# A change to a kernel

A Trainium2 kernel in Tile for eight cores. Each change is traced through the code before it is run; then its result is given, and at the end why.

## The inputs

From the reference program:

~~~python
kernel_name = 'mk_recurrent_d1_jaxref_r4_c27aff'
~~~

The reference program's inputs, by name, type and shape, before any split over the cores:

~~~text
L0_attn_hidden_states: bfloat16 [2, 2048, 1024]
L0_attn_w_qkv: bfloat16 [1536, 1024]
L0_attn_b_qkv: bfloat16 [1536]
L0_attn_w_dense: bfloat16 [1024, 1024]
L0_attn_b_dense: bfloat16 [1024]
L0_ffn_W: bfloat16 [1024, 1024]
L0_ffn_b: bfloat16 [1024]
L0_ffn_A: bfloat16 [1024, 32]
L0_ffn_Bmat: bfloat16 [32, 1024]
L0_ffn_LiMEs: bfloat16 [8, 32]
~~~

## The kernel

This version passes the check below. Lines that stand in the diff are not repeated here, as marked.

~~~python
import numpy as np
import ml_dtypes
import concourse.tile as tile
import concourse.bass as bass
from concourse import mybir
A = mybir.AluOpType
F = mybir.ActivationFunctionType
BF = mybir.dt.bfloat16
F32 = mybir.dt.float32
PSUM = bass.MemoryType.PSUM
X = mybir.AxisListType.X
GROUPS = [list(range(8))]
S = 2048
CH = 256
def input_shard_spec():
    return {
        "L0_attn_w_qkv": (("core_b", "hbm"), None),
        "L0_attn_b_qkv": (("core_b", "hbm"),),
    }
def _consts():
    d = np.arange(0, 32, 2, dtype=np.float32) / 32
    inv = 1.0 / (np.float32(1000000.0) ** d)
    fr = np.outer(np.arange(S, dtype=np.float32), inv)
    emb = np.concatenate([fr, fr], -1).T
    cos = np.tile(np.cos(emb), (4, 1))
    sin = np.tile(np.sin(emb), (4, 1))
    eye = np.eye(128, dtype=np.float32)
    rot32 = np.zeros((32, 32), np.float32)
    for m in range(32):
        if m < 16:
            rot32[m + 16, m] = -1.0
        else:
            rot32[m - 16, m] = 1.0
    rot = np.kron(np.eye(4, dtype=np.float32), rot32)
    reps = []
    for g in range(2):
        r = np.zeros((128, 128), np.float32)
        p = np.zeros((128, 128), np.float32)
# ... lines 39 to 47 stand in the diff
    segs.append((q0, 0, 128, 0, True))
    segs.append((q0, 128, 128, 0, False))
    segs.append((q0 + 1, 128, 128, 0, True))
    lo = max(0, 2 * c - 6)
    for j in range(lo, 2 * c):
        segs.append((j, 0, 256, 0, False))
    if c >= 4:
        j = 2 * c - 7
        segs.append((j, 0, 128, 0, False))
        segs.append((j, 128, 128 if c in (5, 7) else 64, 64, False))
        segs.append((j - 1, 0, 64, 64, False))
        if c >= 6:
            segs.append((3, 0, 256, 64, False))
    return segs
def _slots(c):
    slots, cur, used = [], [], 0
    for kt, q, n, p0, tri in _segments(c):
        while n:
            take = min(n, 512 - used)
            cur.append((kt, q, take, p0, tri, used))
            used += take
            q += take
            n -= take
            if used == 512:
                slots.append((cur, used))
                cur, used = [], 0
# ... lines 74 to 79 stand in the diff
    wqkv, bqkv = ins["L0_attn_w_qkv"], ins["L0_attn_b_qkv"]
    wd, bd = ins["L0_attn_w_dense"], ins["L0_attn_b_dense"]
    W, b, Am, Bm, Li = (ins["L0_ffn_" + k] for k in ("W", "b", "A", "Bmat", "LiMEs"))
    out = outs[0]
    mats_np, cs_np = _consts()
    mats_d = nc.inline_tensor(mats_np, name="mats_c")
# ... lines 86 to 91 stand in the diff
        P2 = st.enter_context(tc.tile_pool(name="p2", bufs=2))
        P3 = st.enter_context(tc.tile_pool(name="p3", bufs=3))
        PP = st.enter_context(tc.tile_pool(name="pp", bufs=6))
# ... lines 95 to 225 stand in the diff
        LiT = P1.tile([32, 8], BF, name="LiT")
        LiS = P1.tile([8, 32], BF, name="LiS")
        Baug = P1.tile([33, 1024], BF, name="Baug")
        bdr = P1.tile([1, 1024], BF, name="bdr")
# ... lines 230 to 259 stand in the diff
                    nc.tensor.matmul(ph[:, 0:8], lhsT=xa[:, k, 128 * u : 128 * u + 128, 1], rhs=AW[:, k, 32:40], start=(k == 0), stop=False)
# ... lines 261 to 278 stand in the diff
            nc.vector.tensor_reduce(m2[:], pm[:], axis=X, op=A.max)
            nc.vector.tensor_scalar(m2[:], m2[:], 1e-6, None, op0=A.max)
            r2 = P1.tile([2, 1], F32, name="r2")
# ... lines 282 to 289 stand in the diff
            nc.vector.tensor_copy(sc2[:], pb[:])
            lg = P1.tile([128, 2, 8], F32, name="lg")
            nc.vector.tensor_scalar(lg[:], hs[:, :, 0, :], sc2[:, 0:1], None, op0=A.mult)
            nc.vector.scalar_tensor_tensor(lg[:], hs[:, :, 1, :], sc2[:, 1:2], lg[:], op0=A.mult, op1=A.add)
            m8 = P1.tile([128, 2, 8], F32, name="m8")
# ... lines 295 to 300 stand in the diff
            nc.vector.tensor_tensor(lg[:], lg[:], sm[:].to_broadcast([128, 2, 8]), op=A.mult)
            for u in range(2):
# ... lines 303 to 308 stand in the diff
            nc.vector.tensor_tensor(mk[:], mk[:], lg[:], op=A.mult)
            nc.vector.tensor_reduce(sm[:], mk[:], axis=X, op=A.add)
            nc.vector.tensor_scalar(sm[:], sm[:], 1e-9, None, op0=A.add)
# ... lines 312 to 390 stand in the diff
~~~

## The check

Each version is built for the chip and then run in the instruction-level simulator with its race detector on. The run must end, and the outputs must be finite and agree with the reference within bounds. A version can fail by a data race, a semaphore race, a deadlock, NaN or inf, wrong values, a read of memory that it has not written, or a refusal by the build. The simulator fills memory that was never written with NaN and refuses most reads of bytes that still belong to an earlier tile. Tile gives a tile its slot at its first write; tiles of one tag take their slots in the order in which the code first writes them, while other ready work may be reordered; a deadlock over slots is found when the kernel is built.

## Change 1, to the kernel above

~~~diff
--- before.py
+++ after.py
@@ -39,9 +39,11 @@
         r[32 * g : 32 * g + 32] = np.tile(np.eye(32, dtype=np.float32), (1, 4))
         p[32 * g : 32 * g + 32] = np.tile(rot32, (1, 4))
         reps += [r, p]
-    mats = np.concatenate([eye, rot] + reps, 1)
+    neg = np.zeros((128, 33), np.float32)
+    neg[:, [0, 1, 32]] = -1.0
+    mats = np.concatenate([eye, rot] + reps + [neg], 1)
     bf = ml_dtypes.bfloat16
-    return mats.astype(bf), np.concatenate([cos, sin], 1).astype(bf)
+    return mats.astype(bf), np.stack([cos, sin], 1).astype(bf)
 def _segments(c):
     segs = []
     q0 = 2 * c
@@ -74,6 +76,32 @@
     if cur:
         slots.append((cur, used))
     return slots
+class _Fill:
+    def __init__(self):
+        self.q = []
+        self.now = 0
+    def add(self, gen, ready=0):
+        e = [gen, ready]
+        self.q.append(e)
+        return e
+    def _step(self, e):
+        r = next(e[0], None)
+        if r is None:
+            self.q.remove(e)
+            return 0.0
+        if isinstance(r, tuple):
+            e[1] = self.now + r[1]
+            return 0.0
+        return r
+    def pull(self, budget):
+        while budget > 0:
+            e = next((e for e in self.q if e[1] <= self.now), None)
+            if e is None:
+                return
+            budget -= self._step(e)
+    def drain(self, e):
+        while e in self.q:
+            self._step(e)
 def kernel(tc, ins, outs):
     nc = tc.nc
     x = ins["L0_attn_hidden_states"]
@@ -86,6 +114,7 @@
     cs_d = nc.inline_tensor(cs_np, name="cossin_c")
     pid = nc.sync.partition_id()
     bq_i = pid // 4
+    ET = mybir.EngineType
     from contextlib import ExitStack
     with ExitStack() as st:
         P1 = st.enter_context(tc.tile_pool(name="p1", bufs=1))
@@ -95,131 +124,18 @@
         ps_s = st.enter_context(tc.tile_pool(name="ps_s", bufs=2, space=PSUM))
         ps_c = st.enter_context(tc.tile_pool(name="ps_c", bufs=2, space=PSUM))
         ps_m = st.enter_context(tc.tile_pool(name="ps_m", bufs=2, space=PSUM))
-        mats = P1.tile([128, 768], BF, name="mats")
-        nc.scalar.dma_start(mats[:], mats_d[:, :])
+        st.enter_context(tc.manual_schedule(engines={ET.PE, ET.Activation, ET.SP}))
+        mats = P1.tile([128, 801], BF, name="mats")
         eye, rot = mats[:, 0:128], mats[:, 128:256]
         rep = [(mats[:, 256 + 256 * g : 384 + 256 * g], mats[:, 384 + 256 * g : 512 + 256 * g]) for g in range(2)]
+        neg = mats[:, 768:801]
         wqT = P1.tile([128, 8, 384], BF, name="wqT")
-        nc.sync.dma_start_transpose(wqT[:], wqkv[:, :])
-        cs = P1.tile([128, 2 * S], BF, name="cs")
-        nc.scalar.dma_start(cs[:], cs_d[:, :])
-        bq = P1.tile([128, 2], F32, name="bq")
-        bkv = P1.tile([128, 1], F32, name="bkv")
-        bq_b = P1.tile([128, 2], BF, name="bq_b")
-        bkv_b = P1.tile([128, 1], BF, name="bkv_b")
-        for g in range(2):
-            o = g * 192
-            nc.scalar.dma_start(bq_b[:, g : g + 1], bqkv[o : o + 128].unsqueeze(1))
-            nc.scalar.dma_start(bkv_b[32 * g : 32 * g + 32, :], bqkv[o + 128 : o + 160].unsqueeze(1))
-            nc.scalar.dma_start(bkv_b[64 + 32 * g : 96 + 32 * g, :], bqkv[o + 160 : o + 192].unsqueeze(1))
-        nc.gpsimd.tensor_copy(bq[:], bq_b[:])
-        nc.gpsimd.tensor_copy(bkv[:], bkv_b[:])
         wkv = P1.tile([128, 8, 4, 32], BF, name="wkv")
-        wv4 = wqT[:].rearrange("p k (g c) -> p k g c", g=2)
-        nc.gpsimd.tensor_copy(wkv[:, :, 0:2, :], wv4[:, :, :, 128:160])
-        nc.gpsimd.tensor_copy(wkv[:, :, 2:4, :], wv4[:, :, :, 160:192])
-        ones = P1.tile([128, 128], BF, name="ones")
-        nc.gpsimd.memset(ones[:], 1.0)
-        mhalf = P1.tile([128, 4], F32, name="mhalf")
-        nc.gpsimd.memset(mhalf[:], -0.5)
+        wrow = P1.tile([33, 384], BF, name="wrow")
         QT = [P1.tile([128, S], BF, name=f"QT{g}") for g in range(2)]
         KT = [P1.tile([128, S], BF, name=f"KT{g}") for g in range(2)]
         V = P1.tile([128, 16, 64], BF, name="V")
         xoT = P1.tile([128, 8, 512], BF, name="xoT")
-        def layernorm(xt, n, dst):
-            stt = P3.tile([128, 2, 2, 6], F32, name="stt", tag="stt")
-            mv = P3.tile([128, 2, 2], F32, name="mv", tag="mv")
-            rs = P3.tile([128, 2, 1], F32, name="rs", tag="rs")
-            for i in range(n):
-                for k in range(2):
-                    nc.vector.bn_stats(stt[:, i, k, :], xt[:, i, 512 * k : 512 * k + 512])
-                nc.vector.bn_aggr(mv[:, i, :], stt[:, i, :, :])
-            nc.gpsimd.tensor_scalar(rs[:, 0:n, :], mv[:, 0:n, 1:2], 1e-5, None, op0=A.add)
-            nc.gpsimd.tensor_tensor(rs[:, 0:n, :], rs[:, 0:n, :], mhalf[:, 0:n].unsqueeze(2), op=A.pow)
-            for i in range(n):
-                xn = P3.tile([128, 1024], BF, name="xn", tag="xn")
-                nc.vector.tensor_scalar(xn[:], xt[:, i, :], mv[:, i, 0:1], rs[:, i, :], op0=A.subtract, op1=A.mult)
-                nc.sync.dma_start_transpose(dst[:, :, 128 * i : 128 * i + 128], xn[:])
-        def prep(t):
-            xnT = P2.tile([128, 8, 512], BF, name="xnT", tag="xnT")
-            for u in range(2):
-                r0 = 512 * t + 256 * u
-                xt = P3.tile([128, 2, 1024], BF, name="xt", tag="xt")
-                nc.sync.dma_start(xt[:], x[bass.ds(bq_i, 1), r0 : r0 + 256, :].rearrange("o (n p) d -> p (o n) d", p=128))
-                layernorm(xt, 2, xnT[:, :, 256 * u : 256 * u + 256])
-            tok = slice(512 * t, 512 * t + 512)
-            cos, sin = cs[:, 512 * t : 512 * t + 512], cs[:, S + 512 * t : S + 512 * t + 512]
-            pk = ps_m.tile([128, 512], F32, name="pk", tag="m")
-            for k in range(8):
-                nc.tensor.matmul(pk[:], lhsT=wkv[:, k, :, :].rearrange("p a c -> p (a c)"), rhs=xnT[:, k, :], start=(k == 0), stop=(k == 7))
-            tk = P2.tile([64, 2, 512], BF, name="tk", tag="tk")
-            vT = P2.tile([128, 512], BF, name="vT", tag="vT")
-            nc.vector.scalar_tensor_tensor(tk[:, 0, :], pk[0:64, :], bkv[0:64, :], cos[0:64, :], op0=A.add, op1=A.mult)
-            nc.vector.scalar_tensor_tensor(tk[:, 1, :], pk[0:64, :], bkv[0:64, :], sin[0:64, :], op0=A.add, op1=A.mult)
-            nc.vector.tensor_scalar(vT[64:128, :], pk[64:128, :], bkv[64:128, :], None, op0=A.add)
-            for g in range(2):
-                pr = ps_m.tile([128, 512], F32, name="pr", tag="m")
-                nc.tensor.matmul(pr[:], lhsT=rep[g][0][0:64, :], rhs=tk[:, 0, :], start=True, stop=False)
-                nc.tensor.matmul(pr[:], lhsT=rep[g][1][0:64, :], rhs=tk[:, 1, :], start=False, stop=True)
-                nc.scalar.copy(KT[g][:, tok], pr[:])
-            pv = ps_m.tile([128, 4, 64], BF, name="pv", tag="m")
-            for i in range(4):
-                nc.tensor.transpose(pv[:, i, :], vT[64:128, 128 * i : 128 * i + 128], eye[64:128, 64:128])
-            nc.vector.tensor_copy(V[:, 4 * t : 4 * t + 4, :], pv[:])
-            for g in range(2):
-                pq = ps_m.tile([128, 512], F32, name="pq", tag="m")
-                for k in range(8):
-                    nc.tensor.matmul(pq[:], lhsT=wqT[:, k, 192 * g : 192 * g + 128], rhs=xnT[:, k, :], start=(k == 0), stop=(k == 7))
-                tq = P2.tile([128, 2, 512], BF, name="tq", tag="tq")
-                nc.vector.scalar_tensor_tensor(tq[:, 0, :], pq[:], bq[:, g : g + 1], cos, op0=A.add, op1=A.mult)
-                nc.vector.scalar_tensor_tensor(tq[:, 1, :], pq[:], bq[:, g : g + 1], sin, op0=A.add, op1=A.mult)
-                p2 = ps_m.tile([128, 512], F32, name="p2", tag="m")
-                nc.tensor.matmul(p2[:], lhsT=eye, rhs=tq[:, 0, :], start=True, stop=False)
-                nc.tensor.matmul(p2[:], lhsT=rot, rhs=tq[:, 1, :], start=False, stop=True)
-                nc.vector.tensor_copy(QT[g][:, tok], p2[:])
-        rall = P1.tile([128, 16, 8], F32, name="rall")
-        def attention(c, g, dst):
-            cd = ps_c.tile([128, 512], F32, name="cd", tag="cd")
-            slots = _slots(c)
-            for si, (pieces, w) in enumerate(slots):
-                Ps = []
-                for hp in range(2):
-                    sc = ps_s.tile([128, 2, 512], F32, name="sc", tag="sc")
-                    for kt, q, n, p0, tri, col in pieces:
-                        for hh in range(2):
-                            h = 2 * hp + hh
-                            r = slice(32 * h, 32 * h + 32)
-                            nc.tensor.matmul(sc[:, hh, col : col + n], lhsT=KT[g][r, 128 * kt : 128 * kt + 128],
-                                             rhs=QT[g][r, CH * c + q : CH * c + q + n], start=True, stop=True, tile_position=(32 * h, 0))
-                    P = PP.tile([128, 2, 512], BF, name="P", tag="P")
-                    nc.scalar.activation(P[:, :, 0:w], sc[:, :, 0:w], F.Exp, scale=1.0 / 32)
-                    for kt, q, n, p0, tri, col in pieces:
-                        if tri:
-                            nc.gpsimd.affine_select(P[:, :, col : col + n], P[:, :, col : col + n], [[0, 2], [1, n]], A.is_ge, 0.0, base=0, channel_multiplier=-1)
-                    Ps.append(P)
-                for pi, (kt, q, n, p0, tri, col) in enumerate(pieces):
-                    first = si == 0 and pi == 0
-                    last = si == len(slots) - 1 and pi == len(pieces) - 1
-                    for which in range(2):
-                        for h in range(4):
-                            lhsT = V[p0:128, kt, 32 * g : 32 * g + 32] if which == 0 else ones[p0:128, 0:32]
-                            nc.tensor.matmul(cd[32 * h : 32 * h + 32, 256 * which + q : 256 * which + q + n], lhsT=lhsT,
-                                             rhs=Ps[h // 2][p0:128, h % 2, col : col + n], start=(first and which == 0), stop=(last and which == 1),
-                                             tile_position=(p0, 32 * h), skip_group_check=True)
-            T = P2.tile([128, 256], F32, name="T", tag="T")
-            R = rall[:, 2 * c + g, :]
-            RT = P2.tile([128, 256], F32, name="RT", tag="RT")
-            nc.vector.transpose(T[:], cd[:, 256:512])
-            nc.vector.reciprocal(R, T[:].rearrange("p (b j) -> p b j", j=32)[:, :, 0])
-            nc.vector.transpose(RT[:].rearrange("p (b j) -> p b j", j=32), R.unsqueeze(2).to_broadcast([128, 8, 32]))
-            nc.vector.tensor_tensor(dst, cd[:, 0:256].rearrange("p (s t) -> p s t", t=64), RT[:].rearrange("p (s t) -> p s t", t=64), op=A.mult)
-        xo = P1.tile([128, 4, 1024], BF, name="xo")
-        def own_ln():
-            for i in range(4):
-                for bb in range(2):
-                    nc.sync.dma_start(xo[64 * bb : 64 * bb + 64, i, :], x[bb, bass.ds(pid * 64 + 512 * i, 64), :])
-            for u in range(2):
-                layernorm(xo[:, 2 * u : 2 * u + 2, :], 2, xoT[:, :, 256 * u : 256 * u + 256])
         WT = P1.tile([128, 8, 1024], BF, name="WT")
         wdT = P1.tile([128, 8, 1024], BF, name="wdT")
         AW = P1.tile([128, 8, 40], BF, name="AW")
@@ -230,30 +146,200 @@
         b8 = P1.tile([1, 8], BF, name="b8")
         zpT = P1.tile([33, 512], BF, name="zpT")
         zT = P1.tile([32, 512], BF, name="zT")
-        u_t = P1.tile([128, 4, 1024], BF, name="u_t")
-        def weights():
-            nc.sync.dma_start_transpose(WT[:], W[:, :])
-            nc.sync.dma_start_transpose(wdT[:], wd[:, :])
-            nc.scalar.dma_start(AW[:, :, 0:32], Am[:, :].rearrange("(k p) r -> p k r", p=128))
+        u_t = P1.tile([128, 8, 512], BF, name="u_t")
+        xres = P1.tile([128, 8, 512], BF, name="xres")
+        xo = {}
+        ones = P1.tile([128, 128], BF, name="ones")
+        mhalf = P1.tile([128, 4], F32, name="mhalf")
+        rall = P1.tile([128, 16, 8], F32, name="rall")
+        mxs = P1.tile([128, 8, 2], F32, name="mxs")
+        UNITS = [(0, 256), (256, 256), (512, 512), (1024, 512), (1536, 512)]
+        nu = len(UNITS)
+        stb = [P1.tile([128, n // 128, 33], BF, name=f"stb{i}") for i, (r, n) in enumerate(UNITS)]
+        cst = {}
+        xt = {}
+        def load_x(u):
+            r0, n = UNITS[u]
+            xt[u] = []
+            for r in range(r0, r0 + n, 256):
+                t_ = P3.tile([128, 2, 1024], BF, name="xt", tag="xt")
+                nc.sync.dma_start(t_[:], x[bass.ds(bq_i, 1), r : r + 256, :].rearrange("o (n p) d -> p (o n) d", p=128))
+                xt[u] += [t_[:, 0, :], t_[:, 1, :]]
+        xTs = {}
+        def load_xT(u):
+            r0, n = UNITS[u]
+            xTs[u] = P3.tile([128, 8, 512], BF, name="xT", tag="xT")[:, :, 0:n]
+            nc.sync.dma_start_transpose(xTs[u], x[bass.ds(bq_i, 1), r0 : r0 + n, :].rearrange("o t d -> (o t) d"))
+        def load_cs(u, eng):
+            r0, n = UNITS[u]
+            cst[u] = P3.tile([128, 2, 512], BF, name="cst", tag="cst")[:, :, 0:n]
+            eng.dma_start(cst[u], cs_d[:, :, r0 : r0 + n])
+        load_x(0)
+        nc.sync.dma_start_transpose(wqT[:], wqkv[:, :])
+        nc.scalar.dma_start(mats[:], mats_d[:, :])
+        load_xT(0)
+        load_cs(0, nc.scalar)
+        bq2 = bqkv[:].rearrange("(o g c) -> o g c", o=1, g=2)
+        nc.gpsimd.memset(wrow[:], 0.0)
+        nc.scalar.dma_start(wrow[2:3, 0:256].rearrange("p (g c) -> p g c", g=2), bq2[:, :, 0:128])
+        nc.scalar.dma_start(wrow[2:3, 256:384].rearrange("p (a g c) -> p a g c", a=2, g=2)[:, 0], bq2[:, :, 128:160])
+        nc.scalar.dma_start(wrow[2:3, 256:384].rearrange("p (a g c) -> p a g c", a=2, g=2)[:, 1], bq2[:, :, 160:192])
+        load_x(1)
+        load_xT(1)
+        load_cs(1, nc.sync)
+        load_x(2)
+        load_xT(2)
+        load_cs(2, nc.sync)
+        for s_ in stb:
+            nc.gpsimd.memset(s_[:], 0.0)
+        nc.gpsimd.memset(ones[:], 1.0)
+        nc.gpsimd.memset(mhalf[:], -0.5)
+        nc.gpsimd.memset(zpT[32:33, :], 1.0)
+        wv4 = wqT[:].rearrange("p k (g c) -> p k g c", g=2)
+        nc.vector.tensor_copy(wkv[:, :, 0:2, :], wv4[:, :, :, 128:160])
+        nc.vector.tensor_copy(wkv[:, :, 2:4, :], wv4[:, :, :, 160:192])
+        psum = ps_m.tile([128, 512], F32, name="pws", tag="m")
+        for k in range(8):
+            nc.tensor.matmul(psum[0:33, 0:256], lhsT=neg, rhs=wv4[:, k, :, 0:128], start=(k == 0), stop=False, skip_group_check=True)
+        for k in range(8):
+            nc.tensor.matmul(psum[0:33, 256:384], lhsT=neg, rhs=wkv[:, k, :, :].rearrange("p a c -> p (a c)"), start=False, stop=(k == 7), skip_group_check=True)
+        whi = P1.tile([33, 384], BF, name="whi")
+        nc.scalar.copy(wrow[0:2, :], psum[0:2, 0:384])
+        nc.scalar.copy(whi[32:33, :], psum[32:33, 0:384])
+        nc.vector.tensor_tensor(wrow[32:33, :], psum[32:33, 0:384], whi[32:33, :], op=A.subtract)
+        rstd = [P1.tile([128, n // 128], F32, name=f"rs{i}") for i, (r, n) in enumerate(UNITS)]
+        rsb = [P1.tile([128, n // 128], BF, name=f"rsb{i}") for i, (r, n) in enumerate(UNITS)]
+        def ln_stats(src, mv):
+            stt = P3.tile([128, 2, 6], F32, name="stt", tag="stt")
+            for k in range(2):
+                nc.vector.bn_stats(stt[:, k, :], src[:, 512 * k : 512 * k + 512])
+            nc.vector.bn_aggr(mv, stt[:])
+        def stats(u):
+            nt = UNITS[u][1] // 128
+            E = nc.vector if u == 0 else nc.gpsimd
+            mv = P3.tile([128, 4, 2], F32, name="mv", tag="mv")
+            ve = P3.tile([128, 4], F32, name="ve", tag="ve")
+            for i in range(nt):
+                ln_stats(xt[u][i], mv[:, i, :])
+                yield 0.3
+            s_, v = stb[u], ve[:, 0:nt]
+            E.tensor_scalar(v, mv[:, 0:nt, 1], 1e-5, None, op0=A.add)
+            nc.gpsimd.tensor_tensor(rstd[u][:], v, mhalf[:, 0:nt], op=A.pow)
+            E.tensor_copy(s_[:, :, 0], mv[:, 0:nt, 0])
+            E.tensor_copy(s_[:, :, 32], mv[:, 0:nt, 0])
+            E.tensor_tensor(s_[:, :, 1], mv[:, 0:nt, 0], s_[:, :, 0], op=A.subtract)
+            E.tensor_copy(rsb[u][:], rstd[u][:])
+            E.tensor_tensor(s_[:, :, 2], v, rstd[u][:], op=A.mult)
+        def prep(u):
+            r0, n = UNITS[u]
+            nt = n // 128
+            tok = slice(r0, r0 + n)
+            first = u == 0
+            fsm = n / 2400.0
+            pt = ps_m.tile([128, 2, 512], BF, name="pt", tag="m")
+            for i in range(nt):
+                nc.tensor.transpose(pt[0:33, 0, 128 * i : 128 * i + 128], stb[u][:, i, :], eye)
+                nc.tensor.transpose(pt[:, 1, 128 * i : 128 * i + 128], rsb[u][:, i : i + 1].to_broadcast([128, 128]), eye)
+            yield 0.06 * nt * 2
+            rows = P2.tile([33, 512], BF, name="rows", tag="rows")
+            rB = P2.tile([128, 512], BF, name="rB", tag="rB")
+            crs = P2.tile([128, 2, 512], BF, name="crs", tag="crs")
+            (nc.scalar.copy if first else nc.vector.tensor_copy)(rows[:, 0:n], pt[0:33, 0, 0:n])
+            nc.vector.tensor_copy(rB[:, 0:n], pt[:, 1, 0:n])
+            E = nc.vector if u < 2 else nc.gpsimd
+            for a in range(2):
+                E.tensor_tensor(crs[:, a, 0:n], cst[u][:, a, :], rB[:, 0:n], op=A.mult)
+            cos, sin = crs[:, 0, 0:n], crs[:, 1, 0:n]
+            pk = ps_m.tile([128, 512], F32, name="pk", tag="m")[:, 0:n]
+            for k in range(8):
+                nc.tensor.matmul(pk, lhsT=wkv[:, k, :, :].rearrange("p a c -> p (a c)"), rhs=xTs[u][:, k, :], start=(k == 0), stop=False)
+                yield fsm
+            nc.tensor.matmul(pk, lhsT=wrow[:, 256:384], rhs=rows[:, 0:n], start=False, stop=True)
+            yield fsm
+            tk = P2.tile([64, 2, 512], BF, name="tk", tag="tk")
+            vT = P1.tile([128, 512], BF, name="vT", tag="vT")
+            nc.vector.tensor_tensor(tk[:, 0, 0:n], pk[0:64, :], cos[0:64, :], op=A.mult)
+            nc.vector.tensor_tensor(tk[:, 1, 0:n], pk[0:64, :], sin[0:64, :], op=A.mult)
+            (nc.scalar.copy if first else nc.vector.tensor_copy)(vT[64:128, 0:n], pk[64:128, :])
+            pqs = {}
+            def q_proj(g):
+                pq = ps_m.tile([128, 512], F32, name="pq", tag="m")[:, 0:n]
+                for k in range(8):
+                    nc.tensor.matmul(pq, lhsT=wqT[:, k, 192 * g : 192 * g + 128], rhs=xTs[u][:, k, :], start=(k == 0), stop=False)
+                    yield fsm
+                nc.tensor.matmul(pq, lhsT=wrow[:, 128 * g : 128 * g + 128], rhs=rows[:, 0:n], start=False, stop=True)
+                yield fsm
+                tq = P2.tile([128, 2, 512], BF, name="tq", tag="tq")
+                nc.vector.tensor_tensor(tq[:, 1, 0:n], pq, sin, op=A.mult)
+                nc.vector.tensor_tensor(tq[:, 0, 0:n], pq, cos, op=A.mult)
+                pqs[g] = tq
+            def k_rep(g):
+                pr = ps_m.tile([128, 512], F32, name="pr", tag="m")[:, 0:n]
+                nc.tensor.matmul(pr, lhsT=rep[g][0][0:64, :], rhs=tk[:, 0, 0:n], start=True, stop=False)
+                nc.tensor.matmul(pr, lhsT=rep[g][1][0:64, :], rhs=tk[:, 1, 0:n], start=False, stop=True)
+                (nc.scalar.copy if first else nc.vector.tensor_copy)(KT[g][:, tok], pr)
+                return 2 * fsm
+            def q_rot(g):
+                p2 = ps_m.tile([128, 512], F32, name="p2", tag="m")[:, 0:n]
+                nc.tensor.matmul(p2, lhsT=rot, rhs=pqs[g][:, 1, 0:n], start=True, stop=True)
+                nc.vector.tensor_tensor(QT[g][:, tok], p2, pqs[g][:, 0, 0:n], op=A.add)
+                return fsm
+            def v_tr():
+                pv = ps_m.tile([128, 4, 64], BF, name="pv", tag="m")
+                for i in range(nt):
+                    nc.tensor.transpose(pv[:, i, :], vT[64:128, 128 * i : 128 * i + 128], eye[64:128, 64:128])
+                nc.vector.tensor_tensor(V[:, r0 // 128 : r0 // 128 + nt, :], pv[:, 0:nt, :], rstd[u][:].unsqueeze(2).to_broadcast([128, nt, 64]), op=A.mult)
+                return 0.05 * nt
+            yield from q_proj(0)
+            yield k_rep(0)
+            yield q_rot(0)
+            yield from q_proj(1)
+            yield k_rep(1)
+            yield q_rot(1)
+            yield v_tr()
+        def own_ln(i):
+            mv = P3.tile([128, 4, 2], F32, name="mv", tag="mv")
+            rs = P3.tile([128, 1], F32, name="rso", tag="rso")
+            ln_stats(xo[i], mv[:, 0, :])
+            nc.gpsimd.tensor_scalar(rs[:], mv[:, 0, 1:2], 1e-5, None, op0=A.add)
+            nc.gpsimd.tensor_tensor(rs[:], rs[:], mhalf[:, 0:1], op=A.pow)
+            xn = P2.tile([128, 1024], BF, name="xn", tag="xn")
+            nc.vector.tensor_scalar(xn[:], xo[i][:], mv[:, 0, 0:1], rs[:], op0=A.subtract, op1=A.mult)
+            nc.sync.dma_start_transpose(xoT[:, :, 128 * i : 128 * i + 128], xn[:])
+        def load_own():
+            for bb in range(2):
+                for h in range(2):
+                    src = x[bb, 1024 * h : 1024 * h + 1024, :].rearrange("(c s t) d -> s c t d", s=8, t=32)[bass.ds(pid, 1)]
+                    xo[2 * bb + h] = P2.tile([128, 1024], BF, name="xo", tag="xo")
+                    nc.sync.dma_start(xo[2 * bb + h][:], src.rearrange("s c t d -> (s c) t d"))
+        def load_res():
+            for bb in range(2):
+                for o in range(2):
+                    j = 32 * (2 * bb + o)
+                    src = x[bb, :, 512 * o : 512 * o + 512].rearrange("(c s t) d -> s t c d", s=8, t=32)[bass.ds(pid, 1)]
+                    nc.sync.dma_start(xres[j : j + 32, :, :], src.rearrange("s t c d -> (s t) c d"))
+        def load_small():
+            nc.sync.dma_start(AW[:, :, 0:32], Am[:, :].rearrange("(k p) r -> p k r", p=128))
+            nc.sync.dma_start(LiS[:], Li[:, :])
+            nc.sync.dma_start(Baug[0:32, :], Bm[:, :])
+            nc.sync.dma_start(Baug[32:33, :], b[:].unsqueeze(0))
+            nc.sync.dma_start(bdr[:], bd[:].unsqueeze(0))
+            nc.sync.dma_start(b8[:], b[0:8].unsqueeze(0))
+            nc.gpsimd.tensor_scalar(Baug[0:32, :], Baug[0:32, :], 0.5, None, op0=A.mult)
+        def router():
             nc.gpsimd.tensor_copy(AW[:, :, 32:40], WT[:, :, 0:8])
-            nc.scalar.dma_start(LiS[:], Li[:, :])
-            nc.scalar.dma_start(Baug[0:32, :], Bm[:, :])
-            nc.scalar.dma_start(Baug[32:33, :], b[:].unsqueeze(0))
-            nc.gpsimd.tensor_scalar(Baug[0:32, :], Baug[0:32, :], 0.5, None, op0=A.mult)
-            nc.scalar.dma_start(bdr[:], bd[:].unsqueeze(0))
-            nc.scalar.dma_start(b8[:], b[0:8].unsqueeze(0))
-            nc.gpsimd.memset(zpT[32:33, :], 1.0)
             pl = ps_m.tile([32, 8], BF, name="pl", tag="m")
             nc.tensor.transpose(pl[:], LiS[:], eye[0:8, 0:8])
             nc.vector.tensor_copy(LiT[:], pl[:])
-        def router():
             pz = ps_m.tile([32, 512], F32, name="pz", tag="m")
             for k in range(8):
                 nc.tensor.matmul(pz[:], lhsT=AW[:, k, 0:32], rhs=xoT[:, k, :], start=(k == 0), stop=(k == 7))
+                yield 0.22
             nc.vector.tensor_copy(zT[:], pz[:])
             xa = xoT[:].rearrange("p k (a two) -> p k a two", two=2)
             za = zT[:].rearrange("p (a two) -> p a two", two=2)
             hs = P1.tile([128, 2, 2, 8], F32, name="hs")
+            yield ("wait", 1)
             for u in range(2):
                 ph = ps_m.tile([128, 16], F32, name="ph", tag="m")
                 for k in range(8):
@@ -261,18 +347,21 @@
                 nc.tensor.matmul(ph[:, 0:8], lhsT=ones[0:1, :], rhs=b8[:], start=False, stop=True)
                 nc.tensor.matmul(ph[:, 8:16], lhsT=za[:, 128 * u : 128 * u + 128, 1], rhs=LiT[:], start=True, stop=True)
                 nc.vector.tensor_copy(hs[:, u, :, :].rearrange("p a e -> p (a e)"), ph[:])
+                yield 0.4
             mx = P1.tile([128, 2], F32, name="mx")
             for a in range(2):
                 nc.vector.tensor_reduce(mx[:, a : a + 1], hs[:, :, a, :], axis=mybir.AxisListType.XY, op=A.max, apply_absolute_value=True)
-            mxs = P1.tile([128, 8, 2], F32, name="mxs")
             with tc.collective(replica_groups=GROUPS, shared_outs=[mxs[:]], sems=1) as cc:
                 (recv,) = cc.sems
                 n = cc.remote_dma_broadcast_einops(mxs[:], mx[:], remote_sem=recv, repeat="R p f -> S p R f")
                 cc.wait_inc(recv, n, acquire=[mxs[:]])
+            yield ("wait", 4)
             mg = P1.tile([128, 2], F32, name="mg")
             nc.vector.tensor_reduce(mg[:], mxs[:].rearrange("p r a -> p a r"), axis=X, op=A.max)
             eyef = P1.tile([128, 128], F32, name="eyef")
             nc.gpsimd.tensor_copy(eyef[:], eye)
+            onef = P1.tile([2, 128], F32, name="onef")
+            nc.gpsimd.memset(onef[:], 1.0)
             pm = ps_m.tile([2, 128], F32, name="pm", tag="m")
             nc.tensor.transpose(pm[:], mg[:], eyef[:])
             m2 = P1.tile([2, 1], F32, name="m2")
@@ -282,8 +371,7 @@
             nc.vector.reciprocal(r2[:], m2[:])
             dg = P1.tile([2, 2], F32, name="dg")
             nc.vector.tensor_scalar(dg[:], eyef[0:2, 0:2], r2[:], 0.5, op0=A.mult, op1=A.mult)
-            onef = P1.tile([2, 128], F32, name="onef")
-            nc.gpsimd.memset(onef[:], 1.0)
+            yield ("wait", 1)
             pb = ps_m.tile([128, 2], F32, name="pb", tag="m")
             nc.tensor.matmul(pb[:], lhsT=onef[:], rhs=dg[:], start=True, stop=True)
             sc2 = P1.tile([128, 2], F32, name="sc2")
@@ -295,6 +383,7 @@
             sm = P1.tile([128, 2, 1], F32, name="sm")
             nc.vector.tensor_reduce(sm[:], lg[:], axis=X, op=A.max)
             nc.vector.tensor_tensor(lg[:], lg[:], sm[:].to_broadcast([128, 2, 8]), op=A.subtract)
+            yield ("wait", 1)
             nc.scalar.activation(lg[:], lg[:], F.Exp)
             nc.vector.tensor_reduce(sm[:], lg[:], axis=X, op=A.add)
             nc.vector.reciprocal(sm[:], sm[:])
@@ -303,6 +392,7 @@
                 nc.vector.max(m8[:, u, :], lg[:, u, :])
             mk = P1.tile([128, 2, 8], F32, name="mk")
             nc.vector.tensor_tensor(mk[:], lg[:], m8[:, :, 1:2].to_broadcast([128, 2, 8]), op=A.subtract)
+            yield ("wait", 1)
             nc.scalar.activation(mk[:], mk[:], F.Exp, scale=-2.0)
             nc.vector.tensor_scalar(mk[:], mk[:], 1.0, None, op0=A.add)
             nc.vector.reciprocal(mk[:], mk[:])
@@ -312,79 +402,186 @@
             nc.vector.reciprocal(sm[:], sm[:])
             wb = P1.tile([128, 2, 8], BF, name="wb")
             nc.vector.tensor_tensor(wb[:], mk[:], sm[:].to_broadcast([128, 2, 8]), op=A.mult)
+            yield ("wait", 1)
             pw = ps_m.tile([8, 2, 128], BF, name="pw", tag="m")
             for u in range(2):
                 nc.tensor.transpose(pw[:, u, :], wb[:, u, :], eye)
             wT = P1.tile([8, 256], BF, name="wT")
             nc.vector.tensor_copy(wT[:], pw[:].rearrange("p u a -> p (u a)"))
+            yield ("wait", 1)
             pp = ps_m.tile([32, 256], F32, name="pp", tag="m")
             nc.tensor.matmul(pp[:], lhsT=LiS[:], rhs=wT[:], start=True, stop=True)
             nc.vector.tensor_tensor(zpT[0:32, :].rearrange("p (a two) -> p a two", two=2), za,
                                     pp[:].unsqueeze(2).to_broadcast([32, 256, 2]), op=A.mult)
-        def gate(i):
-            for o in range(2):
-                pg = ps_m.tile([128, 512], F32, name="pg", tag="m")
-                oc = slice(512 * o, 512 * o + 512)
-                for k in range(8):
-                    nc.tensor.matmul(pg[:], lhsT=xoT[:, k, 128 * i : 128 * i + 128], rhs=WT[:, k, oc], start=(k == 0), stop=False)
-                nc.tensor.matmul(pg[:], lhsT=zpT[:, 128 * i : 128 * i + 128], rhs=Baug[:, oc], start=False, stop=True)
-                th = P2.tile([128, 512], F32, name="th", tag="th")
-                nc.scalar.activation(th[:], pg[:], F.Tanh, scale=0.5)
-                nc.vector.scalar_tensor_tensor(u_t[:, i, oc], th[:], 1.0, pg[:], op0=A.add, op1=A.mult)
-        sends = {}
-        def finish(i):
-            snd = sends[i]
-            rcv = P2.tile([128, 8, 2, 64], BF, name="rcv", tag="rcv")
+            yield ("wait", 1)
+        TILES4 = [(bb, o, 32 * (2 * bb + o), slice(512 * o, 512 * o + 512)) for bb in range(2) for o in range(2)]
+        def gate(c):
+            pg = ps_m.tile([128, 512], F32, name="pg", tag="m")
+            for k in range(9):
+                for bb, o, j, oc in TILES4:
+                    tk_ = slice(256 * bb + 32 * c, 256 * bb + 32 * c + 32)
+                    lhsT, rhs = (xoT[:, k, tk_], WT[:, k, oc]) if k < 8 else (zpT[:, tk_], Baug[:, oc])
+                    nc.tensor.matmul(pg[j : j + 32, :], lhsT=lhsT, rhs=rhs, start=(k == 0), stop=(k == 8), tile_position=(0, j), skip_group_check=True)
+                yield 0.22
+            th = P2.tile([128, 512], F32, name="th", tag="th")
+            yield ("wait", 1)
+            nc.scalar.activation(th[:], pg[:], F.Tanh, scale=0.5)
+            nc.vector.scalar_tensor_tensor(u_t[:, c, :], th[:], 1.0, pg[:], op0=A.add, op1=A.mult)
+        sends, recvs = {}, {}
+        def exchange(c):
+            snd = sends[c]
+            rcv = P2.tile([128, 8, 2, 32], BF, name="rcv", tag="rcv")
             with tc.collective(replica_groups=GROUPS, shared_outs=[rcv[:]], sems=1) as cc:
                 (recv,) = cc.sems
                 n = cc.remote_dma_broadcast_einops(rcv[:].rearrange("p r g t -> p r (g t)"), snd[:].rearrange("p s g t -> p (s g t)"),
                                                    remote_sem=recv, rearrange="R p (S c) -> S p R c")
                 cc.wait_inc(recv, n, acquire=[rcv[:]])
-            for o in range(2):
-                oc = slice(512 * o, 512 * o + 512)
-                pd = ps_m.tile([128, 512], F32, name="pd", tag="m")
-                nc.tensor.matmul(pd[:], lhsT=ones[0:1, :], rhs=bdr[:, oc], start=True, stop=False, skip_group_check=True)
-                for k in range(8):
-                    for bb in range(2):
-                        nc.tensor.matmul(pd[64 * bb : 64 * bb + 64, :], lhsT=rcv[:, 4 * bb + k // 2, k % 2, :], rhs=wdT[:, k, oc],
-                                         start=False, stop=(k == 7), tile_position=(0, 64 * bb), skip_group_check=True)
-                tf = P2.tile([128, 512], F32, name="tf", tag="tf")
-                ot = P2.tile([128, 512], BF, name="ot", tag="ot")
-                nc.vector.scalar_tensor_tensor(tf[:], pd[:], 0.5, u_t[:, i, oc], op0=A.mult, op1=A.mult)
-                nc.vector.tensor_tensor(ot[:], tf[:], xo[:, i, oc], op=A.add)
-                og = P2.tile([128, 8, 512], BF, name="og", tag="og")
-                with tc.collective(replica_groups=GROUPS, shared_outs=[og[:]], sems=1) as cc:
-                    (recv,) = cc.sems
-                    n = cc.remote_dma_broadcast_einops(og[:], ot[:], remote_sem=recv, repeat="R p f -> S p R f")
-                    cc.wait_inc(recv, n, acquire=[og[:]])
-                for bb in range(2):
-                    (nc.sync if bb else nc.scalar).dma_start(out[bb, 512 * i : 512 * i + 512, oc].rearrange("(r t) d -> t r d", t=64), og[64 * bb : 64 * bb + 64, :, :])
-        def att(c):
-            if c % 2 == 0:
-                sends[c // 2] = P2.tile([128, 8, 2, 64], BF, name="snd", tag="snd")
+            recvs[c] = rcv
+        def finish(c):
+            rcv = recvs[c]
+            pd = ps_m.tile([128, 512], F32, name="pd", tag="m")
+            for bb, o, j, oc in TILES4:
+                nc.tensor.matmul(pd[j : j + 32, :], lhsT=ones[0:1, 0:32], rhs=bdr[:, oc], start=True, stop=False, tile_position=(0, j), skip_group_check=True)
+            yield 0.22
+            for k in range(8):
+                for bb, o, j, oc in TILES4:
+                    nc.tensor.matmul(pd[j : j + 32, :], lhsT=rcv[:, 4 * bb + k // 2, k % 2, :], rhs=wdT[:, k, oc],
+                                     start=False, stop=(k == 7), tile_position=(0, j), skip_group_check=True)
+                yield 0.22
+            tf = P1.tile([128, 512], F32, name="tf", tag="tf")
+            ot = P2.tile([128, 512], BF, name="ot", tag="ot")
+            nc.vector.scalar_tensor_tensor(tf[:], pd[:], 0.5, u_t[:, c, :], op0=A.mult, op1=A.mult)
+            (nc.vector if c == 7 else nc.gpsimd).tensor_tensor(ot[:], tf[:], xres[:, c, :], op=A.add)
+            og = P2.tile([128, 8, 512], BF, name="og", tag="og")
+            with tc.collective(replica_groups=GROUPS, shared_outs=[og[:]], sems=1) as cc:
+                (recv,) = cc.sems
+                n = cc.remote_dma_broadcast_einops(og[:], ot[:], remote_sem=recv, repeat="R p f -> S p R f")
+                cc.wait_inc(recv, n, acquire=[og[:]])
+            for bb, o, j, oc in TILES4:
+                nc.sync.dma_start(out[bb, CH * c : CH * c + CH, oc].rearrange("(r t) d -> t r d", t=32), og[j : j + 32, :, :])
+        steps = []
+        for c in range(8):
             for g in range(2):
-                s0 = 4 * (c % 2)
-                attention(c, g, sends[c // 2][:, s0 : s0 + 4, g, :])
-        prep(0)
-        prep(1)
-        att(0)
-        att(1)
-        prep(2)
-        att(2)
-        prep(3)
-        own_ln()
-        weights()
-        att(3)
-        router()
-        gate(0)
-        finish(0)
-        att(4)
-        gate(1)
-        finish(1)
-        att(5)
-        gate(2)
-        finish(2)
-        att(6)
-        gate(3)
-        att(7)
-        finish(3)
+                sl = _slots(c)
+                for si, (pieces, w) in enumerate(sl):
+                    steps.append((c, g, si, len(sl), pieces, w))
+        N = len(steps)
+        Pt, cds = {}, {}
+        def qk(s, hp):
+            c, g, si, ns, pieces, w = steps[s]
+            sc = ps_s.tile([128, 2, 512], F32, name="sc", tag="sc")
+            for kt, q, n, p0, tri, col in pieces:
+                for hh in range(2):
+                    h = 2 * hp + hh
+                    r = slice(32 * h, 32 * h + 32)
+                    nc.tensor.matmul(sc[:, hh, col : col + n], lhsT=KT[g][r, 128 * kt : 128 * kt + 128],
+                                     rhs=QT[g][r, CH * c + q : CH * c + q + n], start=True, stop=True, tile_position=(32 * h, 0))
+            return sc
+        def ex(s, hp, sc):
+            c, g, si, ns, pieces, w = steps[s]
+            P = PP.tile([128, 2, 512], BF, name="P", tag="P")
+            nc.scalar.activation(P[:, :, 0:w], sc[:, :, 0:w], F.Exp, scale=1.0 / 32)
+            for kt, q, n, p0, tri, col in pieces:
+                if tri:
+                    nc.gpsimd.affine_select(P[:, :, col : col + n], P[:, :, col : col + n], [[0, 2], [1, n]], A.is_ge, 0.0, base=0, channel_multiplier=-1)
+            Pt[s, hp] = P
+        def pv(s):
+            c, g, si, ns, pieces, w = steps[s]
+            if si == 0:
+                cds[c, g] = ps_c.tile([128, 512], F32, name="cd", tag="cd")
+            cd = cds[c, g]
+            for pi, (kt, q, n, p0, tri, col) in enumerate(pieces):
+                first = si == 0 and pi == 0
+                last = si == ns - 1 and pi == len(pieces) - 1
+                for which in range(2):
+                    for h in range(4):
+                        lhsT = V[p0:128, kt, 32 * g : 32 * g + 32] if which == 0 else ones[p0:128, 0:32]
+                        nc.tensor.matmul(cd[32 * h : 32 * h + 32, 256 * which + q : 256 * which + q + n], lhsT=lhsT,
+                                         rhs=Pt[s, h // 2][p0:128, h % 2, col : col + n], start=(first and which == 0), stop=(last and which == 1),
+                                         tile_position=(p0, 32 * h), skip_group_check=True)
+            if si == ns - 1:
+                if g == 0:
+                    sends[c] = P2.tile([128, 8, 2, 32], BF, name="snd", tag="snd")
+                dst = sends[c][:, :, g, :]
+                T = P1.tile([128, 256], F32, name="T", tag="T")
+                R = rall[:, 2 * c + g, :]
+                RT = P1.tile([128, 256], F32, name="RT", tag="RT")
+                nc.vector.transpose(T[:], cd[:, 256:512])
+                nc.vector.reciprocal(R, T[:].rearrange("p (b j) -> p b j", j=32)[:, :, 0])
+                nc.vector.transpose(RT[:].rearrange("p (b j) -> p b j", j=32), R.unsqueeze(2).to_broadcast([128, 8, 32]))
+                nc.vector.tensor_tensor(dst, cd[:, 0:256].rearrange("p (s t) -> p s t", t=32), RT[:].rearrange("p (s t) -> p s t", t=32), op=A.mult)
+        fill = _Fill()
+        need = {}
+        for _ in stats(0):
+            pass
+        for _ in prep(0):
+            pass
+        for _ in stats(1):
+            pass
+        need[1] = fill.add(prep(1))
+        su2 = fill.add(stats(2))
+        need[2] = fill.add(prep(2))
+        own_done = False
+        def late_loads():
+            load_x(3)
+            load_xT(3)
+            load_cs(3, nc.sync)
+            load_own()
+            load_x(4)
+            load_xT(4)
+            load_cs(4, nc.sync)
+            nc.sync.dma_start_transpose(WT[:], W[:, :])
+            load_small()
+        def later_loads():
+            nc.sync.dma_start_transpose(wdT[:], wd[:, :])
+            load_res()
+            for i, t_ in enumerate((xTs[4][:, 0, 510:512], wdT[:, 7, 1022:1024], xTs[3][:, 0, 510:512])):
+                nc.gpsimd.tensor_copy(mxs[:, i, :], t_)
+        def own_all():
+            for i in range(4):
+                own_ln(i)
+                yield 0.4
+        first_of = {}
+        for s, (c, g, si, ns, pieces, w) in enumerate(steps):
+            first_of.setdefault(c, s)
+        scs = {}
+        scs[0, 0] = qk(0, 0)
+        scs[0, 1] = qk(0, 1)
+        queued = set()
+        for s in range(N + 1):
+            fill.now = s
+            if s == 1:
+                late_loads()
+                fill.add(stats(3), 8)
+                need[3] = fill.add(prep(3), 8)
+                fill.add(own_all(), 10)
+                fill.add(stats(4), 14)
+                need[4] = fill.add(prep(4), 14)
+                fill.add(router(), 22)
+                for c in range(8):
+                    fill.add(gate(c), 24 + 2 * c)
+            if s == 16:
+                later_loads()
+            if s < N:
+                ex(s, 0, scs.pop((s, 0)))
+            if s + 1 < N:
+                c1 = steps[s + 1][0]
+                for u in range(1, nu):
+                    if UNITS[u][0] < CH * c1 + CH and u in need:
+                        fill.drain(need[u])
+                scs[s + 1, 0] = qk(s + 1, 0)
+            fill.pull(0.45)
+            if s < N:
+                ex(s, 1, scs.pop((s, 1)))
+            if s + 1 < N:
+                scs[s + 1, 1] = qk(s + 1, 1)
+            if s >= 1:
+                pv(s - 1)
+                c, g, si, ns, _, _ = steps[s - 1]
+                if si == ns - 1 and g == 1:
+                    exchange(c)
+                    fill.add(finish(c), max(s + 3, 32 + 3 * c) if c < 7 else s)
+            fill.pull(0.5)
+        while fill.q:
+            fill.now += 1
+            fill.pull(1000.0)
~~~

### Trace

1. The hunks, in order.
 - `_consts`: adds `neg` [128,33], so mats becomes 801 wide; `cs` is stacked as [128,2,S].
 - `_Fill`: a build-time queue of generators with `ready` times.
 - Setup: `manual_schedule` for PE, Activation and SP; LayerNorm is folded into extra matmul rows (`wrow`, `rows`, `stb`); tags xt, xT and cst get 3 slots.
 - `stats`, `prep` and `own_ln` become generators or per-tile functions.
 - Loads are split into `load_own`, `load_res` and `load_small`.
 - `router` becomes a generator with waits; `mxs` moves out of it.
 - `gate`, `exchange` and `finish` work per chunk, in four 32-column tiles.
 - Attention is split into `qk`, `ex` and `pv`; a main loop interleaves everything through `fill.pull`.

2. Constants and `wrow`. 6·128+33 = 801, matching the tile. `neg` has -1 in columns 0, 1 and 32, so `psum` rows 0, 1 and 32 hold minus the column sums. Row 2 holds the bias and row 32 the residual `psum - whi`. The matching `rows` are mean-high, mean-low, std and mean-high. The product is -mean·S + std·bias, and the factor rstd arrives through `crs` or `rstd[u]`. The arithmetic is right. Columns 256:384 open with `start=False` after `start=(k == 0)` cleared the bank over quadrants 0 and 1, so the first write overwrites, as the Trainium skill's PSUM page states.

3. SBUF bytes per partition, each tile rounded to 32.
 - P1: 69984 through WT and wdT; AW, LiT, LiS, Baug, bdr and b8 bring 74848; zpT, zT, u_t and xres 93280; ones, mhalf, rall and mxs 94144; stb 95328; whi, rs, rsb and vT 97440; router tiles 99552; tf, T and RT 103648.
 - P2: 2·(5·1024+6·2048+8192) = 51200.
 - P3: 3·(4096+8192+2048+160) = 43488.
 - PP: 6·2048 = 12288.
 - The sum is 210624 against about 212,800. It fits by about 2,200 bytes.

4. SP order against slots. Could `load_own` block SP for ever? xo has 2 slots, so xo[2] waits for `own_ln(0)` on the vector engine. That writes xn slot 0 and needs no later SP work. xo[3] waits for `own_ln(1)`, which writes xn slot 1. Only `own_ln(2)` needs the SP transpose of xn[0], and all xo loads stand before it. The eighth xt tile waits for `stats(3)`, vector work on tiles loaded earlier. xT[4] and cst[4] wait for `prep(1)`. No cycle appears.

5. Are stats emitted before the matching prep when `drain` jumps the queue? Step counts per chunk and g are 1, 2, 3, 4, 5, 5, 5, 5, so N = 60. Chunk 1 begins at step 2, chunk 2 at 6, chunk 4 at 20, chunk 6 at 40. `need[1]` drains at s=1, after `stats(1)` ran directly. `stats(2)` yields 0.3 four times during s=1 and ends at s=2; `need[2]` drains at s=5. `stats(3)` runs at s=8, before the drain at 19. These orders hold.

6. `gate` reads `zpT[:, tk_]` at k=8; `zpT[0:32]` is written only in the last segment of `router`. What keeps gates behind the router? Only queue position and `ready`: `fill.add(router(), 22)` and `fill.add(gate(c), 24 + 2 * c)`. But `pull` takes the first entry with `e[1] <= self.now`, so a router in `("wait", n)` is skipped. The loop needs running by hand.

7. `prep` with n=512 costs 0.48, then 9·0.213, 9·0.213, 0.427, 0.213, 9·0.213, 0.427, 0.213, 0.2. A pull of 0.45 or 0.5 takes three 0.213 items.
 - `prep(3)` starts at s=9 and ends in the first pull of s=15, where `own_all` begins.
 - `own_all` ends at s=16 and `stats(4)` at s=17, where `prep(4)` begins.
 - `prep(4)` has 3 items done at s=17, 9 at 18, 15 at 19, both projections (18) and `k_rep(0)` and `q_rot(0)` at 20, six more at 21, and the rest through the second `q_rot` at 22. It ends at s=23.

8. The router.
 - s=23: k=0..4 of `pz`.
 - s=24: first pull, k=5..7; second pull, `("wait", 1)`, ready 25. `gate(0)` has ready 24, so it emits k=0,1,2.
 - s=25: first pull, both `ph` segments (0.4 each); second pull, the collective and `("wait", 4)`, ready 29. `gate(0)` emits k=3,4,5.
 - s=26: the router is not ready. The first pull gives `gate(0)` k=6,7,8.
 At k=8 the pair is `(zpT[:, tk_], Baug[:, oc])`, emitted on PE at s=26. The router resumes at 29, and six further waits of one step precede its `zpT[0:32, :]` write, so it comes at 35 or later.

9. Does anything else write `zpT[0:32]`? Printed writers are `nc.gpsimd.memset(zpT[32:33, :], 1.0)` in the setup and the late `tensor_tensor`. Rows 0 to 31 have no earlier writer. PE is in `manual_schedule`, so its program order stands. Even if it did not, the reader is traced before the writer, which makes the dependency a write after a read. The matmul takes all 33 partitions. `gate(1)` does the same at s=27. This is no close call: the four-step wait is longer than the nine 0.22 items need.

10. Might a PSUM slot deadlock at build precede it? ps_m has 2 slots. At s=28, `pg(1)` and `pg(2)` are both held. At s=29 the router emits `pm`, which waits on PE for a slot. Its next yield lets `gate(1)` emit its tanh in the same pull. On ACT only `ex(29,0)` lies in front, and its `qk` was emitted earlier. The tanh needs no PE instruction after `pm`, so the slot frees. `pb`, `pw` and `pp` follow the same pattern, and their segments have no ACT step depending on them before the next yield. No cycle found.

11. `mxs` is written by the three gpsimd copies at s=16, reading columns 510:512 of full 512-wide tiles and `wdT`, all loaded. The collective at s=25 lists it in `shared_outs`. Columns 1022:1024 of `wdT` are in bounds.

12. Four column tiles in `gate` and `finish` each start their own quadrant, with `tile_position=(0, j)` matching output partition j; the PSUM page makes quadrants independent. `finish` reads xres and u_t per chunk, both written with matching (bb, o, t) layouts.

13. Weighing. The certain fault is the gate matmul at s=26 reading 32 rows of `zpT` that nothing has written; it holds on every schedule, since the write is traced later. NaN results would only follow from that read. The narrow space total and the slot waits close. Forecast: a refused read of never-written memory.

Verdict before the run: it reads memory that it has not written, or goes out of bounds (chance of passing: 4 in 100).

### Result

The version deadlocked.

~~~text
concourse.bass_interp.DeadlockException: Deadlock detected!
Tile xn_1423 (needed by I-1424, InstTensorScalarPtr from kernel.py::307) is waiting for a slot of tag 'xn' (without tag= or offset=, a tile's tag is its name) of pool 'p2' (bufs=2); all of that tag's slots are held by xn_1366, xn_1412.
Tile rcv_1217 (needed by I-1218, InstRemoteDMABroadcastHostgenTriggerAnt from kernel.py::434) is waiting for a slot of tag 'rcv' (without tag= or offset=, a tile's tag is its name) of pool 'p2' (bufs=2); all of that tag's slots are held by rcv_602, rcv_871.
If the tiles on a line above must be live at the same time, raise bufs= for their tag or give some of them another tag.
Core 0, ins I-1220, InstRemoteDMABroadcastHostgenTriggerAnt from kernel.py::436 deadlocked waiting for instruction I-1218, InstRemoteDMABroadcastHostgenTriggerAnt from kernel.py::434 to complete in instruction I-1220
Core 0, ins I-1221, InstRemoteWaitInc from kernel.py::438 deadlocked waiting for instruction I-1218, InstRemoteDMABroadcastHostgenTriggerAnt from kernel.py::434 to complete in instruction I-1221
Core 0, ins I-1221, InstRemoteWaitInc from kernel.py::438 deadlocked waiting for instruction I-1220, InstRemoteDMABroadcastHostgenTriggerAnt from kernel.py::436 to complete in instruction I-1221
Core 0, ins I-1368, InstDmaTransposeAnt from kernel.py::308 deadlocked waiting for instruction I-1221, InstRemoteWaitInc from kernel.py::438 to start in instruction I-1368
Core 0, ins I-1414, InstDmaTransposeAnt from kernel.py::308 deadlocked waiting for instruction I-1368, InstDmaTransposeAnt from kernel.py::308 to start in instruction I-1414
Core 0, ins I-1414, InstDmaTransposeAnt from kernel.py::308 deadlocked waiting for instruction I-1221, InstRemoteWaitInc from kernel.py::438 to start in instruction I-1414
Core 0, ins I-1425, InstDmaTransposeAnt from kernel.py::308 deadlocked waiting for instruction I-1424, InstTensorScalarPtr from kernel.py::307 to complete in instruction I-1425
[cut]
~~~

## Trying a fix

The message, cut at its end, says `rcv_1217` waits behind `rcv_602` and `rcv_871`. These are the exchanges of chunks 2, 0 and 1, traced at s=12, 2 and 6. Slots return through matmuls of `finish`, which `max(s + 3, 32 + 3 * c)` holds until 32. The `own_ln` transposes (I-1368, I-1414) wait for I-1221 of exchange 2. The router's `pz` needs their `xoT` and precedes `finish(0)` on manually ordered PE: a cycle; `xn_1423` waits behind it. Exchanges 0 to 4 precede s=32, so five slots are needed; sharing tag "th" with `tf` pays for them. The same slip of trusting ready times lets gates read `zpT` before the router writes it (steps 6 to 9) and could let `finish` pass its gate. Explicit waits on the queue entries order both.

~~~diff
--- before.py
+++ after.py
@@ -122,4 +122,5 @@
         P3 = st.enter_context(tc.tile_pool(name="p3", bufs=3))
         PP = st.enter_context(tc.tile_pool(name="pp", bufs=6))
+        PR = st.enter_context(tc.tile_pool(name="prcv", bufs=5))
         ps_s = st.enter_context(tc.tile_pool(name="ps_s", bufs=2, space=PSUM))
         ps_c = st.enter_context(tc.tile_pool(name="ps_c", bufs=2, space=PSUM))
@@ -417,4 +418,6 @@
         TILES4 = [(bb, o, 32 * (2 * bb + o), slice(512 * o, 512 * o + 512)) for bb in range(2) for o in range(2)]
         def gate(c):
+            while rt in fill.q:
+                yield ("wait", 1)
             pg = ps_m.tile([128, 512], F32, name="pg", tag="m")
             for k in range(9):
@@ -431,5 +434,5 @@
         def exchange(c):
             snd = sends[c]
-            rcv = P2.tile([128, 8, 2, 32], BF, name="rcv", tag="rcv")
+            rcv = PR.tile([128, 8, 2, 32], BF, name="rcv", tag="rcv")
             with tc.collective(replica_groups=GROUPS, shared_outs=[rcv[:]], sems=1) as cc:
                 (recv,) = cc.sems
@@ -439,4 +442,6 @@
             recvs[c] = rcv
         def finish(c):
+            while gates[c] in fill.q:
+                yield ("wait", 1)
             rcv = recvs[c]
             pd = ps_m.tile([128, 512], F32, name="pd", tag="m")
@@ -449,5 +454,5 @@
                                      start=False, stop=(k == 7), tile_position=(0, j), skip_group_check=True)
                 yield 0.22
-            tf = P1.tile([128, 512], F32, name="tf", tag="tf")
+            tf = P2.tile([128, 512], F32, name="tf", tag="th")
             ot = P2.tile([128, 512], BF, name="ot", tag="ot")
             nc.vector.scalar_tensor_tensor(tf[:], pd[:], 0.5, u_t[:, c, :], op0=A.mult, op1=A.mult)
@@ -513,4 +518,5 @@
         fill = _Fill()
         need = {}
+        gates = {}
         for _ in stats(0):
             pass
@@ -558,7 +564,7 @@
                 fill.add(stats(4), 14)
                 need[4] = fill.add(prep(4), 14)
-                fill.add(router(), 22)
+                rt = fill.add(router(), 22)
                 for c in range(8):
-                    fill.add(gate(c), 24 + 2 * c)
+                    gates[c] = fill.add(gate(c), 24 + 2 * c)
             if s == 16:
                 later_loads()
~~~

Exchanges 0 to 4 get slots at once. Exchange 5, traced at s=40, waits for `finish(0)`, emitted near s=48, and no DMA transpose or router step follows it. Gates now start at s=35, after the `zpT` write. Space grows by 3072 bytes for `rcv` and falls by 2048 for `tf`: 211648 of about 212,800 by the trace's count. The risks are a tile in a left-out line, later waits over `snd` or `og` slots, and values or races that the deadlock hid. Chance of passing: 66 in 100.

The patched version passed the check.

The run confirms that the build now finds an order and that values and races hold in the simulator; nothing was run on a chip. The patch cures both faults in the code, but no hunk was tested alone. The printed part of the message ends before any matmul, so the link from `pz` to `finish(0)` on PE is read from the code. "so five slots are needed" overstates: exchange 4, at s=30, follows the transposes and the router's collective, so four would likely break this cycle. Sharing tag "th" pays for only 2048 of the 3072 bytes; the other 1024 come out of the free space. The gates give up their early overlap with the router. `exchange(c)` itself could instead move later, with more `snd` slots.

## Why change 1 failed

A waiting transfer holds back whatever the build orders behind it. DMA transposes are ordered against remote sends, so a send without a receive slot stops every later DMA transpose. The slot's reader must therefore not wait for such a transpose, whether through data, through slots or, as here, through the program order of a manually ordered engine. Before the change each `finish(i)` made its exchange directly before the matmuls that read it.

The second rule is that a queue entry's `ready` number is no dependency: `pull` passes over a waiting entry.

On a chip. The build stops while the instructions are being ordered, so no program exists and nothing reaches a chip.

The trace in hindsight. Step 4 went wrong: "No cycle appears." It followed the xo, xn, xT and cst slots but assumed that a transpose waits only for its data and slots, not for remote sends. Step 10 then checked only ps_m, and no step counted tag `rcv`. Step 13's "The narrow space total and the slot waits close" is therefore false for the slot waits.

The fault of steps 6 to 9 is real on a recount, but the first build stopped before it could show. Step 8 miscounts the router's write: after the resume at s=29 five one-step waits precede it, not six, so it comes at s=34, not "at 35 or later"; the order is unchanged. The patched version does not have the fault: each gate yields until the router has left the queue. Since that delays the gates past the `ready` times of the first finishes, the wait on `gates[c]` is needed as well. In the kernel before change 1, `router()` preceded `gate(0)`, and every `finish(i)` came after `own_ln()` and `weights()`.

To carry over. When a change moves a collective away from the code that reads its receive buffer, count how many are emitted before the first reader against the tag's `bufs`. Then check whether that reader stands behind work, such as DMA transposes, that the scheduler orders after the waiting send.
